# A change to a kernel

A Trainium2 kernel in Tile. Each change is traced through the code before it is run; then its result is given, and at the end why.

## The inputs

The reference program's inputs, by name, type and shape:

~~~text
x: float32 [16, 256, 512]
cond_2048: float32 [16, 512]
L0_cond_Wq: float32 [256, 256]
L0_cond_Wo: float32 [256, 256]
L2_cond_W_ih: float32 [512, 1536]
L2_cond_W_hh: float32 [512, 1536]
L2_cond_b_ih: float32 [1536]
L2_cond_b_hh: float32 [1536]
L3_cond_Wq: float32 [256, 256]
L3_cond_Wk: float32 [256, 256]
L3_cond_Wv: float32 [256, 256]
L3_cond_b: float32 [1]
~~~

## The kernel

This version passes the check below. Parts that the changes do not touch are left out, as marked.

~~~python
from contextlib import ExitStack
import numpy as np
import concourse.bass as bass
import concourse.tile as tile
from concourse import mybir
from concourse._compat import with_exitstack
F32 = mybir.dt.float32
U32 = mybir.dt.uint32
AF = mybir.ActivationFunctionType
ALU = mybir.AluOpType
AX = mybir.AxisListType
PSUM = bass.MemoryType.PSUM
P = 128
NEG = -1e30
B, D, T = 16, 256, 512
H0, DK0, R0 = 8, 32, 64
H3, DK3, R3 = 16, 16, 32
ROOM = 288
TAPS = 16
WIN = 32
PART = 16
EARLY = 4
def host_constants():
    cols, parts, at = {}, [], 0
    def put(name, a):
# ... lines 26 to 29 left out
        parts.append(full)
# ... lines 31 to 70 left out
    sections("3", H3, DK3, R3)
    selC = np.zeros((P, 2, P), np.float32)
    for gp in range(2):
        for r in range(P):
            if r % R3 < DK3:
                selC[r, gp, 64 * gp + DK3 * (r // R3) + r % R3] = 1.0
    put("selC", selC.reshape(P, 2 * P))
    slot, sub = np.arange(P) % R3, np.arange(P) // R3
    extra = [DK3, 0]
    for q in range(2):
        e, mine = extra[q], (slot // DK3 == q)
# ... lines 82 to 86 left out
    gsel = np.zeros((P, P), np.float32)
    for base in (0, 32, 64):
        for j in range(4):
            gsel[base + j, 32 * j : 32 * j + 32] = 1.0
            gsel[base + 4 + j, 32 * j : 32 * j + 32] = 1.0
    put("gsel", gsel)
    return np.concatenate(parts, axis=1), cols
# ... lines 94 to 124 left out
        self.engine, self.dur, self.prio, self.deps, self.takes, self.emit, self.mode, self.calls = engine, dur, prio, deps, takes, emit, mode, calls
        self.frees, self.users, self.end = [], [], None
class Plan:
# ... lines 128 to 133 left out
    def lay(self, places, base):
        self.places, self.base = iter(places), base
    def add(self, engine, dur, after, emit, mode=None, calls=1):
        prio = self.base + next(self.places)
# ... lines 138 to 141 left out
    def order(self):
# ... lines 143 to 147 left out
        at, out, mode = {}, [], None
# ... lines 149 to 152 left out
        def begin(n):
# ... lines 154 to 157 left out
            for res, _ in n.takes:
# ... lines 159 to 165 left out
        while ready:
            starts = [(t, n) for n in ready if (n.engine != "PE" or n is head) and (t := begin(n)) is not None]
            assert starts, "no instruction can go on"
            first = min(t for t, _ in starts)
# ... lines 170 to 174 left out
            for res in {r: 0 for r, _ in n.takes}:
                mine = [s for r, s in n.takes if r is res]
                for slot, i in zip(mine, res.pick(len(mine), t)):
# ... lines 178 to 181 left out
            if n.engine == "PE":
# ... lines 183 to 185 left out
                elif t > busy:
# ... lines 187 to 204 left out
def tile_kernel(ctx: ExitStack, tc: tile.TileContext, x, cond, Wq0, Wo0, W_ih, W_hh, b_ih, b_hh,
# ... lines 206 to 208 left out
    KC = D // P
    NT = T // P
    cpool = ctx.enter_context(tc.tile_pool(name="cpool", bufs=1))
    late, general = cols["late"], cols["general"]
    C = {0: cpool.tile([P, general], F32, tag="consts", name="C")}
    nc.sync.dma_start(out=C[0], in_=consts[:, 0:general])
    def cst(name):
        rows, at, n = cols[name]
        base = max(c for c in (0, general, late) if c <= at)
        return C[base][0:rows, at - base : at - base + n]
    ident = cst("ident")
    condT = cpool.tile([P, NT, B], F32, tag="condT", name="condT")
    posT = cpool.tile([P, NT, B], F32, tag="posT", name="posT")
    keysT = cpool.tile([P, B], F32, tag="keysT", name="keysT")
    tables = [nc.dram_tensor(f"table{b}", (ROOM, D), F32, kind="Internal").ap() for b in range(B)]
    togo = cpool.tile([P, NT, B], U32, tag="togo", name="togo")
    onem_dram = nc.dram_tensor("onem", (B, T), F32, kind="Internal").ap()
    flag = cpool.tile([1, 1], mybir.dt.int32, tag="flag", name="flag")
    xT = cpool.tile([P, NT, B, D], F32, tag="xT", name="xT")
    w3 = ctx.enter_context(tc.tile_pool(name="w3", bufs=1))
    upto_recurrence = ctx.enter_context(ExitStack())
# ... lines 230 to 236 stand in the diff
    def send(b, f):
        one = nc.gpsimd.indirect_dma_start(tables[b], bass.IndirectOffsetOnAxis(togo[:, f, b : b + 1], 0), xT[:, f, b], None,
                                           bounds_check=ROOM - 1, oob_is_err=False)
        others = sent_rows.setdefault(b, [])
        for other in others:
            tc.declare_no_dep(one.ins, other.ins, reason="rows of a table are sent to places that differ")
        others.append(one)
    def fetch_table(b, c0, tile_):
        if c0 == 0:
            got = nc.sync.dma_start(out=tile_[:, 0:2], in_=tables[b][0 : 2 * P].rearrange("(c p) d -> p c d", p=P))
        else:
            got = nc.sync.dma_start(out=tile_[0 : ROOM - 2 * P, 2], in_=tables[b][2 * P : ROOM])
        for one in sent_rows[b]:
            tc.add_manual_dep(got.ins, one.ins.name, mybir.DependencyInfo(mybir.DependencyClass.Sync, mybir.DependencyReason.DATA),
# ... lines 251 to 256 left out
    def load_square(pool, w, name, t=None):
        t = pool.tile([P, KC, D], F32, tag=name, name=name) if t is None else t
        nc.sync.dma_start(out=t, in_=w.rearrange("(oc p) c -> p oc c", p=P))
        return t
    def transposed(psm, wnat, oc, kc, name):
        ps = psm.tile([P, T], F32, tag="psm", name=name)
        nc.tensor.transpose(ps[:, 0:P], wnat[:, oc, kc * P : (kc + 1) * P], ident)
        return ps
    def projection(psm, wnat, flat, padded, R, dk, name):
        if padded is not None:
            nc.vector.memset(padded, 0.0)
        for oc in range(KC):
            for kc in range(KC):
                ps = transposed(psm, wnat, oc, kc, f"{name}t{oc}{kc}")
                if flat is not None:
                    nc.scalar.copy(flat[:, kc, oc * P : (oc + 1) * P], ps[:, 0:P])
                if padded is not None:
                    nh = P // dk
                    dst = padded[:, kc, oc * nh * R : (oc + 1) * nh * R].rearrange("p (h r) -> p h r", r=R)
                    nc.vector.tensor_copy(dst[:, :, 0:dk], ps[:, 0:P].rearrange("p (h i) -> p h i", i=dk))
    ENG = {mybir.EngineType.PE, mybir.EngineType.DVE, mybir.EngineType.Activation, mybir.EngineType.Pool}
    LEAD = 5
    class Attention:
        def __init__(self, es, n, H, dk, R, n_tiles, n_small, homes=None, e_homes=None):
# ... lines 281 to 284 left out
            self.work = es.enter_context(tc.tile_pool(name=f"work{n}", bufs=2))
            pS = es.enter_context(tc.tile_pool(name=f"pS{n}", bufs=1, space=PSUM))
            self.pS = [pS.tile([P, 2, T], F32, tag=f"pS{i}", name=f"pS{n}_{i}") for i in range(n_tiles)]
            self.at = 0
            self.pav = es.enter_context(tc.tile_pool(name=f"pav{n}", bufs=1, space=PSUM))
            self.psm = es.enter_context(tc.tile_pool(name=f"psm{n}", bufs=n_small, space=PSUM))
            hold = es.enter_context(tc.tile_pool(name=f"hold{n}", bufs=1))
# ... lines 292 to 295 left out
            for i in range(2):
                v = hold.tile([P, NT * H * R], F32, tag=f"v{i}", name=f"v{n}_{i}") if homes is None else homes[i]
# ... lines 298 to 301 left out
                m = hold.tile([P, NT * P], F32, tag=f"nm{i}", name=f"nm{n}_{i}") if homes is None else homes[2 + i]
# ... lines 303 to 305 left out
            self.qa, self.ka, self.e, self.acc, self.avs, self.rec = ({} for _ in range(6))
# ... lines 307 to 309 left out
        def small(self, name):
            return self.psm.tile([P, T], F32, tag="psm", name=f"{name}_{self.n}")
# ... lines 312 to 315 left out
        def mask_rows(self, b):
            rows = self.home_rows[0:2] if self.home_rows is not None else self.work.tile([2, T], F32, tag="rows", name=f"rows{self.n}_{b}", bufs=1)
# ... lines 318 to 320 left out
        def mask_k(self, b, rows, selK):
            ps = self.small(f"pmk_{b}")
            nc.tensor.matmul(ps, lhsT=selK, rhs=rows, start=True, stop=True)
            mk = self.home_mk if self.home_mk is not None else self.work.tile([P, T], F32, tag="mk", name=f"mk{self.n}_{b}", bufs=1)
            nc.scalar.activation(mk, ps, AF.Identity, bias=cst("row2" + self.n))
            return mk
        def values(self, b, half, xs, wT):
            v = self.V[b % 2]
            ps = self.small(f"pv_{b}_{half}").rearrange("p (c d) -> p c d", d=D)
# ... lines 330 to 334 left out
            for c in range(2):
                nc.scalar.copy(v[:, 2 * half + c, :, 0 : self.dk], ps[:, c].rearrange("p (h i) -> p h i", i=self.dk))
        def project(self, b, g, xs, w, name):
            ps = self.small(f"p{name}_{b}_{g}")
# ... lines 339 to 342 left out
        def q_tile(self, G):
            self.qa[G] = self.work.tile([P, T], F32, tag="qa", name=f"qa{self.n}_{G}", bufs=3)
            return self.qa[G]
        def k_tile(self, G):
            self.ka[G] = self.work.tile([P, T], F32, tag="ka", name=f"ka{self.n}_{G}", bufs=3)
            return self.ka[G]
        def for_max(self, n, jp):
            G, qc = divmod(n, NT)
# ... lines 351 to 356 left out
        def maximum(self, n, jp, ps):
            G, qc = divmod(n, NT)
            R, at = self.R, 2 * self.R * jp
            dst = self.NM[G % 2][:, qc, at : at + 2 * R].rearrange("p (j r) -> p j r", r=R)
            nc.vector.tensor_reduce(dst[:, :, self.dk + 1 : self.dk + 2].rearrange("p j r -> p (j r)"),
                                    ps, AX.X, ALU.max, negate=True)
        def subtract_max(self, G):
            pn = self.small(f"pn_{G}")
            for qc in range(NT):
                nc.tensor.transpose(pn[:, qc * P : (qc + 1) * P], self.NM[G % 2][:, qc, :], ident)
            nc.vector.tensor_tensor(self.qa[G], self.qa[G], pn, ALU.add)
        def for_exp(self, n, jp):
            G, kc = divmod(n, NT)
# ... lines 370 to 375 left out
        def exponential(self, n, jp, ps):
            if n not in self.e:
                self.e[n] = (self.e_homes[n % 3].rearrange("p (j t) -> p j t", t=T) if self.e_homes else
                             self.work.tile([P, self.J, T], F32, tag="e", name=f"e{self.n}_{n}", bufs=3))
            nc.scalar.activation(self.e[n][:, 2 * jp : 2 * jp + 2, :], ps, AF.Exp)
        def weigh(self, n):
            G, kc = divmod(n, NT)
            b, g = divmod(G, self.G)
            R = self.R
            if kc == 0:
                self.acc[G] = self.pav.tile([P, T], F32, tag="pav", name=f"pav{self.n}_{G}")
# ... lines 387 to 389 left out
            if kc == NT - 1:
                self.avs[G] = self.work.tile([P, T], F32, tag="avs", name=f"avs{self.n}_{G}", bufs=self.G + 3)
                nc.scalar.copy(self.avs[G], self.acc[G])
        def invert(self, b):
            ps = self.small(f"pack_{b}")
            pack = cst("pack" + self.n).rearrange("p (g c) -> p g c", c=32)
# ... lines 396 to 400 left out
            rec = self.work.tile([P, P], F32, tag="rec", name=f"rec{self.n}_{b}", bufs=1)
            nc.vector.reciprocal(rec, ps[:, 0:P])
            self.rec[b] = self.work.tile([P, 4, P], F32, tag="recs", name=f"recs{self.n}_{b}", bufs=1)
            nc.vector.tensor_tensor(self.rec[b], rec.unsqueeze(1).broadcast_to([P, 4, P]),
                                    cst("quarter").unsqueeze(2).broadcast_to([P, 4, P]), ALU.mult)
        def normalize(self, b, g):
            G = b * self.G + g
            ps = self.small(f"back_{G}")
            back = cst("back" + self.n).rearrange("p (g c) -> p g c", c=P)
            nc.tensor.matmul(ps, lhsT=back[:, g], rhs=self.rec[b].rearrange("p q c -> p (q c)"), start=True, stop=True)
            pbs = self.work.tile([P, T], F32, tag="pbs", name=f"pbs{self.n}_{G}", bufs=2)
            nc.scalar.copy(pbs, ps)
            nc.gpsimd.tensor_tensor(self.avs[G], self.avs[G], pbs, ALU.mult)
        def run(self):
            pairs = self.J // 2
            N = self.NG * NT
# ... lines 417 to 419 left out
            lo, hi = min(beats[0], -LEAD), max(beats[-1], N)
            def tasks(n, where):
                for f in self.tasks.pop((n, where), ()):
                    f()
            for n in range(lo, hi + 1):
# ... lines 425 to 438 left out
    def conv(f, k, t0):
        acc, lo = yw[t0 // WIN % 3][:, f], t0 - (TAPS - 1) + k
        nc.vector.scalar_tensor_tensor(acc, xT[:, f, :, lo : lo + WIN], condT[:, f, k : k + 1],
                                       xT[:, f, :, t0 : t0 + WIN] if k == 0 else acc, ALU.mult, ALU.add)
    def early_tiles(pool):
        xs = pool.tile([P, NT, TAPS - 1 + EARLY * PART], F32, tag="early", name="early")
        nc.gpsimd.memset(xs[:, :, 0 : TAPS - 1], 0.0)
        return xs, pool.tile([P, NT, PART, TAPS], F32, tag="products", name="products")
    def early(b, w, xs, products):
        if w == 0:
            yield "POOL", 0.7, lambda: nc.gpsimd.tensor_copy(xs[:, :, TAPS - 1 :], xT[:, :, b, 0 : EARLY * PART])
        a = xs[:, :, w * PART : w * PART + TAPS].unsqueeze(2).broadcast_to([P, NT, PART, TAPS])
# ... lines 451 to 453 left out
        y = yw[w // 2][:, :, b, w % 2 * PART : (w % 2 + 1) * PART]
        yield "DVE", 1.3, lambda: nc.vector.tensor_tensor(products, every, condT.unsqueeze(2).broadcast_to([P, NT, PART, TAPS]), ALU.mult)
        yield "DVE", 1.3, lambda: nc.vector.tensor_reduce(y, products, AX.X, ALU.add)
        yield "DVE", 0.2, lambda: nc.vector.tensor_tensor(y, y, xs[:, :, TAPS - 1 + w * PART : TAPS - 1 + (w + 1) * PART], ALU.add)
    w0 = upto_recurrence.enter_context(tc.tile_pool(name="w0", bufs=1))
    wqT = w0.tile([P, KC, D], F32, tag="wqT", name="wqT")
    woT = w0.tile([P, KC, D], F32, tag="woT", name="woT")
    with tc.tile_pool(name="setup0", bufs=1) as sp, tc.tile_pool(name="psetup0", bufs=2, space=PSUM) as pss:
# ... lines 462 to 466 left out
        projection(pss, load_square(sp, Wq0, "wq0nat"), wqT, None, R0, DK0, "wq0")
        projection(pss, load_square(sp, Wo0, "wo0nat"), woT, None, R0, DK0, "wo0")
# ... lines 469 to 482 left out
        ps = pss.tile([P, T], F32, tag="psm", name="pgood")
# ... lines 484 to 490 left out
        ps = pss.tile([P, T], F32, tag="psm", name="places")
        for f in range(NT):
            for f2 in range(f + 1):
                nc.tensor.matmul(ps[:, f * B : (f + 1) * B], lhsT=cst("upto" if f2 == f else "ones"),
                                 rhs=condT[:, f2, :], start=(f2 == 0), stop=(f2 == f))
        flat = posT.rearrange("p f b -> p (f b)")
        nc.vector.tensor_tensor(flat, ps[:, 0 : NT * B], condT.rearrange("p f b -> p (f b)"), ALU.mult)
        nc.vector.tensor_scalar(flat, flat, -1.0, None, ALU.add)
        for f in range(NT):
            nc.tensor.matmul(ps[:, NT * B : NT * B + B], lhsT=cst("ones"), rhs=condT[:, f, :],
                             start=(f == 0), stop=(f == NT - 1))
        nc.vector.tensor_copy(keysT, ps[:, NT * B : NT * B + B])
    nc.vector.memset(gbias, 0.0)
    GATE_R, GATE_Z, GATE_N = 0, 1, 2
# ... lines 505 to 511 stand in the diff
        with ExitStack() as es:
            wp = es.enter_context(tc.tile_pool(name="w0", bufs=1))
            room2 = whh.rearrange("p a b -> p (a b)")
            homes2 = [room2[:, i * KC * T : (i + 1) * KC * T] for i in range(6)]
            C[general] = wp.tile([P, late - general], F32, tag="consts0", name="C0")
            nc.sync.dma_start(out=C[general], in_=consts[:, general:late])
            C[late] = wp.tile([P, 4], F32, tag="quarter", name="C0q")
            nc.sync.dma_start(out=C[late], in_=consts[:, late : late + 4])
            def load_x(b):
                xb = homes2[b % 3].rearrange("p (k t) -> p k t", t=T)
                nc.sync.dma_start(out=xb, in_=x[b].rearrange("(kc p) t -> p kc t", p=P))
                return xb
            G0 = H0 * R0 // P
            wqP = wp.tile([P, KC, H0 * R0], F32, tag="wqP", name="wqP")
# ... lines 526 to 530 left out
            with tc.tile_pool(name="setupG", bufs=1) as sp, tc.tile_pool(name="psetupG", bufs=2, space=PSUM) as pss:
# ... lines 532 to 536 left out
                for dc in range(KC):
                    flat = wonat[:, dc].rearrange("p h r -> p (h r)")
                    for g in range(G0):
                        ps = pss.tile([P, T], F32, tag="psm", name=f"wo0t{dc}{g}")
                        nc.tensor.transpose(ps[:, 0:P], flat[:, g * P : (g + 1) * P], ident)
                        nc.vector.tensor_copy(woP[:, g, dc * P : (dc + 1) * P], ps[:, 0:P])
            xs = {b: load_x(b) for b in range(3)}
            room, V0 = wih.rearrange("p a b -> p (a b)"), NT * H0 * R0
            homes = [room[:, i * V0 : (i + 1) * V0] for i in range(2)] + [room[:, 2 * V0 + i * T : 2 * V0 + (i + 1) * T] for i in range(4)]
            at = Attention(es, "0", H0, DK0, R0, 2, 3, homes, homes2[3:])
            tiles = early_tiles(wp)
            masks = {}
            def masks0(b):
                rows = at.mask_rows(b)
                mk = at.mask_k(b, rows, cst("selK0"))
                ps = at.small(f"pmq_{b}")
                nc.tensor.matmul(ps, lhsT=cst("selQ0"), rhs=rows, start=True, stop=True)
                mq = at.work.tile([P, T], F32, tag="mq", name=f"mq_{b}", bufs=1)
                nc.scalar.copy(mq, ps)
                masks[b] = (mk, mq)
            def project0(b, g):
                mk, mq = masks[b]
                ps = at.project(b, g, xs[b], wqP, "q")
                G = b * at.G + g
                nc.vector.scalar_tensor_tensor(at.q_tile(G), ps, cst("rows0"), mq, ALU.add, ALU.mult)
                nc.vector.scalar_tensor_tensor(at.k_tile(G), ps, cst("rows0"), mk, ALU.add, ALU.mult)
            def finish0(b, j):
                ps = at.small(f"po0_{b}_{j}")
# ... lines 565 to 570 left out
                nc.scalar.copy(xT[:, j, b], ps[:, 0:D])
                if j == NT - 1:
                    for w in range(EARLY if b < B - 1 else 1):
                        for _, _, f in early(b, w, *tiles):
# ... lines 575 to 593 left out
        load_rows(wih, W_ih)
        load_rows(whh, W_hh)
    def attend0_together():
        with ExitStack() as es:
            work = es.enter_context(tc.tile_pool(name="workA", bufs=1))
            pp = es.enter_context(tc.tile_pool(name="psumA", bufs=1, space=PSUM))
# ... lines 600 to 624 left out
            def tiles(name, n, shape, space=work):
                return plan.slots(n), [space.tile(shape, F32, tag=f"{name}{i}", name=f"{name}A{i}") for i in range(n)]
            J, R, NK, TAILK = 4, DK0, 3, ROOM - 2 * P
            GQ = H0 // J
            room, room2, taken = wih.rearrange("p a b -> p (a b)"), whh.rearrange("p a b -> p (a b)"), [0]
            def homes(n, *shape):
                size, lo = int(np.prod(shape)), taken[0]
                taken[0] += n * size
                made = [room2[:, lo + i * size : lo + (i + 1) * size] for i in range(n)]
# ... lines 634 to 662 left out
            ocs, OC = tiles("oc", 1, [P, NK, D])
# ... lines 664 to 668 left out
            def wide(to, left, right, start, stop):
                n = left.shape[1]
                for r in range(0, n, R):
                    nc.tensor.matmul(to[r : min(n, r + R)], lhsT=left[:, r : min(n, r + R)], rhs=right, start=start, stop=stop, skip_group_check=True)
# ... lines 673 to 680 left out
            def gather(b, g0):
# ... lines 682 to 688 left out
                for half in range(2):
# ... lines 690 to 697 left out
                    c = plan.add("ACT", 0.6, [m], lambda half=half, sm=sm: nc.scalar.copy(
# ... lines 699 to 715 left out
                for kc in range(KC):
# ... lines 717 to 722 left out
                    c = plan.add("ACT", 0.41, [m] + means, lambda kc=kc, sm=sm: nc.scalar.copy(XC[xc.i][:, kc, 0:ROOM], SM[:, sm.i][:, 0:ROOM]))
# ... lines 724 to 727 left out
                for g in range(GQ):
# ... lines 729 to 736 left out
                    c = plan.add("ACT", 0.4, [m], lambda sm=sm, k=k: nc.scalar.copy(K[k.i], SM[:, sm.i][:, 0 : ROOM + 1]))
                    d = plan.add("DVE", 0.29, [c], lambda k=k, kt=kt: nc.vector.tensor_tensor(
                        KT[kt.i].rearrange("p (j t) -> p j t", t=TAILK), K[k.i][:, 2 * P : ROOM].unsqueeze(1).broadcast_to([P, J, TAILK]),
                        cst("block4").unsqueeze(2).broadcast_to([P, J, TAILK]), ALU.mult))
# ... lines 741 to 744 left out
                for part in range(2):
                    sm = banks.new()
                    def turn(part=part, sm=sm):
                        for c in range(2) if part == 0 else [2]:
                            for g in range(GQ):
                                _, k, kt = heads[g][:3]
                                src = K[k.i][:, c * P : (c + 1) * P] if c < 2 else KT[kt.i]
                                nc.tensor.transpose(SM[:, sm.i][:, (c % 2) * D + g * P : (c % 2) * D + (g + 1) * P], src, ident)
# ... lines 753 to 755 left out
                    c = plan.add("ACT", 0.6 if part == 0 else 0.38, [m], lambda part=part, sm=sm: nc.scalar.copy(
# ... lines 757 to 760 left out
                n = plan.add("POOL", 0.7, [us.take(u)], lambda: nc.gpsimd.tensor_scalar(
                    U[u.i], cst("key"), keysT[:, b : b + 1], None, ALU.is_lt))
                return v, heads, v_done + [n], turned, u
            def group(g, b, gn, head, v, v_done, turned, cx, opened, u):
# ... lines 765 to 768 left out
                for qc in range(2):
                    st = [banks.new() for _ in range(J)]
# ... lines 771 to 776 left out
                    for jp in range(2):
                        def most(qc=qc, jp=jp, st=st):
                            for lo, some in together_in(st, jp):
                                nc.vector.tensor_reduce(NM[nm.i][:, qc, lo : lo + len(some)], SM[:, some[0] : some[-1] + 1, 0:ROOM], AX.X, ALU.max, negate=True)
# ... lines 781 to 801 left out
                scored, es, done = [], [], []
                for kc in (2, 0, 1):
                    home, e = (es_, e3s)[kc == 2], (es_, e3s)[kc == 2].new()
                    st = [banks.new() for _ in range(J)] if kc < 2 else [tail]
                    es.append((home, e))
                    def scores(kc=kc, st=st):
                        if kc == 2:
                            wide(SM[:, tail.i, 0:ROOM], cst("ones4"), NR[nr.i], False, True)
                            return
                        for own in (True, False):
                            for j in range(J):
                                r = slice(R * j, R * j + R)
                                nc.tensor.matmul(SM[:, st[j].i, 0:ROOM], lhsT=K[k.i][r, kc * P : (kc + 1) * P] if own else cst("ones")[r],
# ... lines 815 to 819 left out
                    for jp in range(2 if kc < 2 else 1):
                        def exponential(jp=jp, st=st, e=e, kc=kc):
# ... lines 822 to 824 left out
                            for lo, some in together_in(st, jp):
                                nc.scalar.activation(E[e.i][:, lo : lo + len(some)], SM[:, some[0] : some[-1] + 1, 0:ROOM], AF.Exp)
# ... lines 827 to 832 left out
                def weigh():
                    for kc in range(NK):
                        for to in (acc, total):
                            if kc == 2:
                                wide(SM[:, to.i, 0:ROOM], V[v.i][:, 2, g * P : (g + 1) * P] if to is acc else U[u.i][:, 2 * R :], E3[es[0][1].i], False, True)
                                continue
                            for j in range(J):
                                r = slice(R * j, R * j + R)
                                left = V[v.i][:, kc, g * P + r.start : g * P + r.stop] if to is acc else U[u.i][:, kc * R : (kc + 1) * R]
                                nc.tensor.matmul(SM[r, to.i, 0:ROOM], lhsT=left, rhs=E[es[kc + 1][1].i][:, j], start=(kc == 0), stop=False, skip_group_check=True)
                last = plan.add("PE", 2.88, done + v_done + [banks.take(acc), banks.take(total)], weigh, mode="c32")
                for home, e in es:
# ... lines 845 to 848 left out
                summed = plan.add("ACT", 0.41, [last, tots.take(tot)], lambda: nc.scalar.copy(TOT[tot.i], SM[:, total.i, 0:ROOM]))
                banks.free(total, summed)
                d = plan.add("DVE", 0.1, [k_done, opened], lambda: nc.vector.tensor_copy(CX[cx.i][:, g, ROOM:], K[k.i][:, ROOM:]))
                c = plan.add("ACT", 0.41, [last, d], lambda: nc.scalar.copy(CX[cx.i][:, g, 0:ROOM], SM[:, acc.i, 0:ROOM]))
# ... lines 853 to 892 left out
            def finish(b, g0, cx, done):
                plan.lay(PLACES["finish"], g0)
                oc, made, put, products = ocs.new(), [], [], []
                for part in range(2):
# ... lines 897 to 902 left out
                    m = plan.add("PE", 1.71 if part == 0 else 0.86, done + [banks.take(sm)] + ([] if part else [ocs.take(oc)]) + made, product, mode="c32")
                    products.append(m)
                    c = plan.add("ACT", 0.6 if part == 0 else 0.38, [m], lambda part=part, sm=sm: nc.scalar.copy(
                        OC[oc.i][:, 0:2].rearrange("p c d -> p (c d)") if part == 0 else OC[oc.i][0 : TAILK + 1, 2],
# ... lines 907 to 909 left out
                    put.append(plan.add("SP", 3.0, [c], lambda part=part: nc.sync.dma_start(
                        out=results[b][0 : 2 * P].rearrange("(c p) d -> p c d", p=P) if part == 0 else results[b][2 * P :],
                        in_=OC[oc.i][:, 0:2] if part == 0 else OC[oc.i][0 : TAILK + 1, 2])))
                cs.free(cx, *products)
                ocs.free(oc, *put)
# ... lines 915 to 928 left out
            def weights(g0, weighed, put):
                plan.lay(PLACES["weights"], g0)
                for t, w, after in ((wih, W_ih, weighed), (whh, W_hh, weighed + put)):
# ... lines 932 to 951 left out
        attend0_together()
    with cmp.Else():
        attend0_all()
    C[late] = w3.tile([P, consts.shape[1] - late], F32, tag="consts3", name="C3")
    nc.sync.dma_start(out=C[late], in_=consts[:, late:])
    wq3T = w3.tile([P, KC, D], F32, tag="wq3T", name="wq3T")
    wk3T = w3.tile([P, KC, D], F32, tag="wk3T", name="wk3T")
    wv3T = w3.tile([P, KC, D], F32, tag="wv3T", name="wv3T")
    b3_sb = w3.tile([P, 1], F32, tag="b3", name="b3_sb")
    nc.sync.dma_start(out=b3_sb, in_=b3.rearrange("(o n) -> o n", o=1).broadcast_to([P, 1]))
    top = w3.tile([P, 2], F32, tag="top", name="top")
    for q in range(2):
        nc.vector.scalar_tensor_tensor(top[:, q : q + 1], cst(f"oneC{q}"), b3_sb, cst(f"maxC{q}"), ALU.mult, ALU.add)
    with ExitStack() as es:
        gp = es.enter_context(tc.tile_pool(name="gru", bufs=2))
# ... lines 967 to 993 stand in the diff
                turned[p] = gp.tile([P, NT, PART, B], F32, tag="turned", name=f"turned_{p}")
            if kc == 0:
                turned["ps"] = psw.tile([P, T], F32, tag="psm", name=f"pt_{p}_{fo}")
            ps = turned["ps"][:, 0 : PART * B]
            for j in range(4):
                nc.tensor.matmul(ps[32 * j : 32 * j + 32], lhsT=wih[:, kc, 2 * T + fo * P + 32 * j : 2 * T + fo * P + 32 * j + 32],
                                 rhs=parts[p][:, kc].rearrange("p s b -> p (s b)"), start=(kc == 0), stop=(kc == NT - 1))
            if kc == NT - 1:
                nc.scalar.activation(turned[p][:, fo].rearrange("p s b -> p (s b)"), ps, AF.Identity, bias=nbias[:, fo : fo + 1])
        def state_part(slot, ps, g):
            for f in range(NT):
                for j in range(4):
                    nc.tensor.matmul(ps[32 * j : 32 * j + 32].rearrange("p (f i) -> p f i", i=32), lhsT=slot[:, f],
                                     rhs=gates(whh, f, j)[:, g], start=False, stop=(f == NT - 1), skip_group_check=True)
        def add_part(p, q):
            dst = xT[:, :, :, p * PART + q : (p + 1) * PART : 2]
# ... lines 1010 to 1018 stand in the diff
                return tl.rearrange("p (f r) -> p f r", r=2 * B)[:, :, B * (t % 2) : B * (t % 2) + B]
            def sbuf(name, shape):
                return gp.tile(shape, F32, tag=name, name=f"{name}_{t}")
            r, rT, hT, zT = (sbuf(n, [P, P]) for n in ("r", "rT", "hT", "zT"))
            rn, pre, nn, omz, d, m = (sbuf(n, [P, NT, B]) for n in ("rn", "pre", "nn", "omz", "d", "m"))
            state_part(slot, pr, GATE_R)
            nc.scalar.activation(r, pr, AF.Sigmoid)
            nc.vector.transpose(rT, r)
            state_part(slot, pn, GATE_N)
            nc.vector.transpose(hT, pn)
            nc.vector.tensor_tensor(rn, mine(hT), mine(rT), ALU.mult)
            nc.vector.tensor_tensor(pre, rn, turned[t // PART][:, :, t % PART], ALU.add)
            state_part(slot, pz, GATE_Z)
            nc.scalar.activation(nn, pre, AF.Tanh)
            halves = [slice(h * NT // 2, (h + 1) * NT // 2) for h in range(2)]
            for h in range(2):
                nc.vector.transpose(zT[:, h * P // 2 : (h + 1) * P // 2], pz[:, h * P // 2 : (h + 1) * P // 2])
            for f in halves:
                nc.scalar.activation(omz[:, f], mine(zT)[:, f], AF.Sigmoid, scale=-1.0)
            nc.vector.tensor_tensor(d, nn, before, ALU.subtract)
            for f in halves:
                nc.vector.tensor_tensor(m[:, f], d[:, f], omz[:, f], ALU.mult)
                nc.vector.tensor_tensor(after[:, f], m[:, f], before[:, f], ALU.add)
# ... lines 1042 to 1047 stand in the diff
        products = room[:, NT * n : NT * (n + PART * TAPS)].rearrange("p (f s k) -> p f s k", f=NT, k=TAPS)
        with tc.manual_schedule(engines=ENG):
            nc.scalar.activation(gp.tile([P, NT], F32, tag="table", name="table", bufs=1), nbias, AF.Sigmoid)
            nc.gpsimd.tensor_copy(xs[:, :, TAPS - 1 :], xT[:, :, B - 1, 0 : EARLY * PART])
            for w in range(1, EARLY):
                for _, _, f in early(B - 1, w, xs, products):
                    f()
            for t in hist:
# ... lines 1056 to 1070 stand in the diff
                take(1, f)
            for t in range(D):
# ... lines 1073 to 1096 stand in the diff
    def attend_all():
        with ExitStack() as es:
            hv = es.enter_context(tc.tile_pool(name="hv", bufs=1))
            homes = [hv.tile([P, NT * H3 * R3], F32, tag=f"hv{i}", name=f"hv{i}") for i in range(2)]
            homes += [wih[:, i, 0 : NT * P] for i in range(2)] + [wih[:, 0, NT * P : NT * P + T]]
            room = whh.rearrange("p a b -> p (a b)")
            at3 = Attention(es, "3", H3, DK3, R3, 3, 1, homes, [room[:, i * 4 * T : (i + 1) * 4 * T] for i in range(3)])
            xs3, mks = {}, {}
            wq3P = wih[:, 2, 0 : KC * H3 * R3].rearrange("p (c n) -> p c n", c=KC)
            wk3P = wih[:, 3, 0 : KC * H3 * R3].rearrange("p (c n) -> p c n", c=KC)
            selK3 = at3.work.tile([2, P], F32, tag="selK3", name="selK3", bufs=1)
            nc.vector.scalar_tensor_tensor(selK3, cst("selA3"), b3_sb[0:2], cst("selK3"), ALU.mult, ALU.add)
            for flat, padded in ((wq3T, wq3P), (wk3T, wk3P)):
                nc.vector.memset(padded, 0.0)
                for kc in range(KC):
                    nc.vector.tensor_copy(padded[:, kc].rearrange("p (h r) -> p h r", r=R3)[:, :, 0:DK3],
                                          flat[:, kc].rearrange("p (h i) -> p h i", i=DK3))
            def turn3(b, kc):
                if kc == 0:
                    xs3[b] = at3.work.tile([P, KC, T], F32, tag="x3", name=f"x3_{b}", bufs=3)
                ps = at3.small(f"px3_{b}_{kc}")
# ... lines 1118 to 1122 left out
            def query3(b, g):
                ps = at3.project(b, g, xs3[b], wq3P, "q")
                nc.scalar.activation(at3.q_tile(b * at3.G + g), ps, AF.Identity, bias=cst("row13"), scale=0.25)
            def key3(b, g):
                ps = at3.project(b, g, xs3[b], wk3P, "k")
                nc.vector.scalar_tensor_tensor(at3.k_tile(b * at3.G + g), ps, cst("rows3"), mks[b], ALU.add, ALU.mult)
            selC = cst("selC")
            def finish3(b, half):
                ps = at3.small(f"po3_{b}_{half}")
# ... lines 1132 to 1134 left out
                o = at3.work.tile([P, T], F32, tag="o", name=f"o_{b}_{half}")
                nc.vector.tensor_tensor(o, xs3[b][:, half, :], ps, ALU.add)
                nc.sync.dma_start(out=out[b, half * P : (half + 1) * P, :], in_=o)
            for b in range(B):
# ... lines 1139 to 1145 left out
                at3.put(o - 5, "end", lambda b=b: at3.values(b, 0, xs3[b], wv3T))
                at3.put(o - 1, "end", lambda b=b: at3.values(b, 1, xs3[b], wv3T))
# ... lines 1148 to 1154 left out
    def attend_together():
        with ExitStack() as es:
            work = es.enter_context(tc.tile_pool(name="workC", bufs=1))
            pp = es.enter_context(tc.tile_pool(name="psumC", bufs=1, space=PSUM))
# ... lines 1159 to 1176 left out
            def tiles(name, n, shape, space=work):
                return plan.slots(n), [space.tile(shape, F32, tag=f"{name}{i}", name=f"{name}C{i}") for i in range(n)]
            NK, G, TAILK = 3, H3 * R3 // P, ROOM - 2 * P
            room = whh.rearrange("p a b -> p (a b)")
            V = [room[:, i * NK * H3 * R3 : (i + 1) * NK * H3 * R3].rearrange("p (c h r) -> p c h r", c=NK, r=R3) for i in range(2)]
            V3 = [t[:, 2].rearrange("p (m q s) r -> p m q s r", m=2, q=2) for t in V]
            E = [wih.rearrange("p a b -> p (a b)")[:, i * 4 * T : (i + 1) * 4 * T].rearrange("p (j t) -> p j t", t=T) for i in range(3)]
# ... lines 1184 to 1188 left out
            ms, NM = tiles("nm", 2, [P, NT, R3])
            mts, MT = tiles("mt", 2, [P, NT, R3])
            as_, A = tiles("a", 7, [P, T])
            x3s, X3 = plan.slots(3), [room[:, 2 * NK * H3 * R3 + i * KC * T : 2 * NK * H3 * R3 + (i + 1) * KC * T].rearrange("p (k t) -> p k t", t=T) for i in range(3)]
# ... lines 1193 to 1206 left out
            def wide(to, left, right, start, stop):
                for j in range(P // R3):
                    nc.tensor.matmul(to[R3 * j : R3 * j + R3], lhsT=left[:, R3 * j : R3 * j + R3], rhs=right, start=start, stop=stop)
            for i in range(2):
                nc.gpsimd.memset(V[i], 0.0)
                for q, e in ((0, DK3), (1, 0)):
                    nc.gpsimd.memset(V[i][:, 0:2, q::2, e : e + 1], 1.0)
                    for j in range(4):
                        nc.gpsimd.memset(V3[i][R3 * j : R3 * j + R3, :, q, j, e : e + 1], 1.0)
                nc.gpsimd.memset(NM[i], 0.0)
                nc.gpsimd.memset(XS[i], 0.0)
            def gather(b, g0):
                plan.lay(PLACES["gather"], g0)
                ub, mk, t, xk, x3, v = us.new(), mks.new(), ts_.new(), xks.new(), x3s.new(), vs.new()
                n = plan.add("DVE", 0.4, [us.take(ub)], lambda: nc.vector.tensor_scalar(
                    UB[ub.i], cst("iota")[:, 0:ROOM], keysT[:, b : b + 1], NEG, ALU.is_ge, ALU.mult))
                for q in range(2):
                    n = plan.add("DVE", 0.4, [n] + ([mks.take(mk)] if q == 0 else []), lambda q=q: nc.vector.tensor_scalar(
                        MK[mk.i][:, q], UB[ub.i], cst(f"oneC{q}"), top[:, q : q + 1], ALU.mult, ALU.add))
# ... lines 1226 to 1233 left out
                for kc in range(KC):
# ... lines 1235 to 1239 left out
                    c = plan.add("ACT", 0.38, [m],
                                 lambda kc=kc, sm=sm: nc.scalar.copy(XK[xk.i][:, kc, 0 : 2 * P], SM[:, sm.i][:, 0 : 2 * P]))
                    c = plan.add("ACT", 0.3, [c],
                                 lambda kc=kc, sm=sm: nc.scalar.copy(
# ... lines 1244 to 1259 left out
                for c0 in range(0, NK, 2):
                    sm = banks.new()
                    some = range(c0, min(c0 + 2, NK))
                    def values(some=some, sm=sm, c0=c0):
                        for c in some:
                            for kc in range(KC):
                                wide(SM[:, sm.i][:, (c - c0) * D : (c - c0 + 1) * D],
                                     XK[xk.i][:, kc, c * P : c * P + P], wv3T[:, kc], kc == 0, kc == KC - 1)
                    m = plan.add("PE", 0.853 * len(some), moved + v_done + [banks.take(sm)] + ([] if c0 else [vs.take(v)]), values, mode="c32")
                    products.append(m)
                    for c in some:
                        def spread(c=c, sm=sm, c0=c0):
                            src = SM[:, sm.i][:, (c - c0) * D : (c - c0 + 1) * D]
                            if c < 2:
                                dst = V[v.i][:, c].rearrange("p (h q) r -> p h (q r)", q=2).rearrange("p h (m i) -> p h m i", i=DK3)
                                nc.scalar.copy(dst[:, :, 0::3], src.rearrange("p (h m i) -> p h m i", m=2, i=DK3))
                                return
                            src = src.rearrange("p (m s q i) -> p m s q i", m=2, q=2, i=DK3)
                            for j in range(4):
                                r = slice(R3 * j, R3 * j + R3)
                                dst = V3[v.i][r, :, :, j, 0:DK3]
                                steps = [list(d) for d in dst.ap]
                                steps[2][0] += DK3
                                nc.scalar.copy(bass.AP(tensor=dst.tensor, offset=dst.offset, ap=steps), src[r, :, j])
# ... lines 1284 to 1287 left out
            def heads(b, hp, g0, mk, xk, x3, moved, turned, made):
                plan.lay(PLACES["heads"], g0 + 2 * hp)
                done = [[], []]
                qt, kt = [qs.new() for _ in range(2)], [ks.new() for _ in range(2)]
                for w, x_, X_, deps, name, n, dur in ((wq3T, x3, X3, turned, "q", T, 1.706), (wk3T, xk, XK, moved + [made], "k", ROOM, 0.963)):
# ... lines 1293 to 1297 left out
                    for q in range(2):
                        if name == "q":
                            c = plan.add("ACT", 0.74, [m], lambda q=q, sm=sm: nc.scalar.activation(
                                Q[qt[q].i], SM[:, sm.i], AF.Identity, bias=cst(f"oneC{q}"), scale=cst(f"scaleC{q}")))
                        else:
                            c = plan.add("DVE", 0.5, [m], lambda q=q, sm=sm: nc.vector.scalar_tensor_tensor(
                                K[kt[q].i][:, 0:ROOM], SM[:, sm.i][:, 0:ROOM], cst(f"headC{q}"), MK[mk.i][:, q], ALU.mult, ALU.add))
# ... lines 1305 to 1307 left out
                for q in range(2):
                    def diagonal(q=q):
                        k = K[kt[q].i]
                        nc.vector.tensor_tensor(k[:, ROOM:].rearrange("p (j k) -> p j k", j=4),
                                                k[:, 2 * P : ROOM].unsqueeze(1).broadcast_to([P, 4, TAILK]),
                                                cst("quarter").unsqueeze(2).broadcast_to([P, 4, TAILK]), ALU.mult)
                    done[q].append(plan.add("DVE", 0.3, [done[q][-1]], diagonal))
                return qt, kt, done, m, last
            def group(g, b, gn, qt, kt, ready, v, v_done):
                plan.lay(PLACES["group"], gn)
                q, R, J = g % 2, R3, P // R3
                nm, mt, e_at = ms.new(), mts.new(), [DK3, 0][q]
                maxed, first = [], []
                for qc in range(NT):
                    st = [banks.new() for _ in range(J)]
# ... lines 1323 to 1328 left out
                    for jp in range(2):
                        def most(qc=qc, jp=jp, st=st):
                            for lo, some in together_in(st, jp):
                                nc.vector.tensor_reduce(NM[nm.i][:, qc, lo : lo + len(some)], SM[:, some[0] : some[-1] + 1, 0:ROOM], AX.X, ALU.max, negate=True)
# ... lines 1333 to 1346 left out
                for kc in range(NK):
                    home, e, st = (es_, e3s)[kc == 2], (es_, e3s)[kc == 2].new(), [banks.new() for _ in range(J if kc < 2 else 1)]
# ... lines 1349 to 1359 left out
                    for jp in range(2 if kc < 2 else 1):
                        def exponential(jp=jp, st=st, e=e, kc=kc):
# ... lines 1362 to 1364 left out
                            for lo, some in together_in(st, jp):
                                nc.scalar.activation(E[e.i][:, lo : lo + len(some)], SM[:, some[0] : some[-1] + 1], AF.Exp)
# ... lines 1367 to 1388 left out
                c = plan.add("ACT", 0.6, [last, as_.take(a)], lambda: nc.scalar.copy(A[a.i], SM[:, acc.i]))
                banks.free(acc, c)
                return a, c, last
            def finish(b, g0, a, done, x3):
# ... lines 1393 to 1396 left out
                for g in range(G):
                    e = [DK3, 0][g % 2]
                    out_.append(plan.add("SP", 2.2, [done[g]] + before, lambda g=g, e=e: nc.sync.dma_start(
                        out=direct.rearrange("(m j q) t -> m q j t", m=2, q=2)[g // 2, g % 2], in_=A[a[g].i][e::R3])))
# ... lines 1401 to 1472 left out
~~~

## The check

Each version is built for the chip and then run in the instruction-level simulator with its race detector on. The run must end, and the outputs must be finite and agree with the reference within bounds. A version can fail by a data race, a semaphore race, a deadlock, NaN or inf, wrong values, a read of memory that it has not written, or a refusal by the build. The simulator fills memory that was never written with NaN and refuses most reads of bytes that still belong to an earlier tile. Tile gives a tile its slot at its first write; tiles of one tag take their slots in the order in which the code first writes them, while other ready work may be reordered; a deadlock over slots is found when the kernel is built.

## Change 1, to the kernel above

~~~diff
--- before.py
+++ after.py
@@ -230,7 +230,7 @@
     ypool = upto_recurrence.enter_context(tc.tile_pool(name="ypool", bufs=1))
     yw = [ypool.tile([P, NT, B, WIN], F32, tag=f"yw{i}", name=f"yw{i}") for i in range(2)]
     whh = cpool.tile([P, NT, 3 * T], F32, tag="whh", name="whh")
-    gbias = cpool.tile([72, P], F32, tag="gbias", name="gbias")
+    gbias = cpool.tile([72, 3 * P], F32, tag="gbias", name="gbias")
     nbias = cpool.tile([P, NT], F32, tag="nbias", name="nbias")
     wih = cpool.tile([P, NT, 3 * T], F32, tag="wih", name="wih")
     sent_rows = {}
@@ -505,7 +505,7 @@
     bi = b_ih.rearrange("(g f j i) -> g j f i", g=3, f=NT, i=32)
     bh = b_hh.rearrange("(g f j i) -> g j f i", g=3, f=NT, i=32)
     for at_row, src, g in ((0, bi, GATE_R), (4, bh, GATE_R), (36, bh, GATE_N), (64, bi, GATE_Z), (68, bh, GATE_Z)):
-        nc.sync.dma_start(out=gbias[at_row : at_row + 4].rearrange("r (f i) -> r f i", i=32), in_=src[g])
+        nc.sync.dma_start(out=gbias[at_row : at_row + 4, g * P : (g + 1) * P].rearrange("r (f i) -> r f i", i=32), in_=src[g])
     nc.sync.dma_start(out=nbias, in_=b_ih[2 * T : 3 * T].rearrange("(f p) -> p f", p=P))
     together = nc.values_load(flag[0:1, 0:1], min_val=0, max_val=1)
     def attend0_all():
@@ -967,27 +967,30 @@
         gw = es.enter_context(tc.tile_pool(name="gruw", bufs=1))
         psg = es.enter_context(tc.tile_pool(name="psg", bufs=1, space=PSUM))
         psw = es.enter_context(tc.tile_pool(name="psw", bufs=2, space=PSUM))
+        pst = es.enter_context(tc.tile_pool(name="pst", bufs=1, space=PSUM))
         yw.append(gw.tile([P, NT, B, WIN], F32, tag="yw2", name="yw2"))
         hist = [gw.tile([P, PART, NT, 2 * B], F32, tag=f"hist{i}", name=f"hist{i}") for i in range(2)]
         def state(t):
             slot = hist[t // PART % 2][:, t % PART]
             at_col = B * ((t + 1) % 2)
             return slot[:, :, at_col : at_col + B], slot
-        sets = [[psg.tile([P, P], F32, tag=f"{n}{i}", name=f"p{n}{i}") for n in "rnz"] for i in range(2)]
-        bias = gw.tile([P, 3, P], F32, tag="bias", name="bias")
+        sets = [psg.tile([P, T], F32, tag=f"set{i}", name=f"set{i}") for i in range(2)]
+        bias = gw.tile([P, 3 * P], F32, tag="bias", name="bias")
         def gates(w, f, j):
             return w[:, f].rearrange("p (g c j i) -> p g j c i", g=3, c=NT, i=32)[:, :, j]
+        def bank(k, g):
+            return sets[k % 2][:, g * P : (g + 1) * P]
         def take(p, f):
             if f == 0:
                 parts[p] = gp.tile([P, NT, PART, B], F32, tag="xw", name=f"xw_{p}", bufs=3)
             lo = p % 2 * PART
-            nc.scalar.copy(parts[p][:, f], yw[p // 2 % 3][:, f, :, lo : lo + PART].rearrange("p b s -> p s b"))
-        def input_part(k, f, g):
+            (nc.scalar.copy if p < 2 else nc.gpsimd.tensor_copy)(parts[p][:, f], yw[p // 2 % 3][:, f, :, lo : lo + PART].rearrange("p b s -> p s b"))
+        def input_part(k, f):
             xw, s0 = parts[2 * k // PART], 2 * k % PART
             x2 = xw[:, f, s0 : s0 + 2].rearrange("p s b -> p (s b)")
             for j in range(4):
-                nc.tensor.matmul(sets[k % 2][0 if g == GATE_R else 2][32 * j : 32 * j + 32].rearrange("p (f i) -> p f i", i=32),
-                                 lhsT=x2, rhs=gates(wih, f, j)[:, g], start=False, stop=False, skip_group_check=True)
+                nc.tensor.matmul(sets[k % 2][32 * j : 32 * j + 32, 0 : 2 * P].rearrange("p (g f i) -> p g f i", g=2, i=32),
+                                 lhsT=x2, rhs=gates(wih, f, j)[:, 0:2], start=False, stop=False, skip_group_check=True)
         def turned_part(p, q):
             fo, kc = divmod(q, NT)
             if q == 0:
@@ -1010,9 +1013,9 @@
             at_col = B * ((q + 1) % 2)
             src = hist[p % 2][:, q::2, :, at_col : at_col + B].rearrange("p s f b -> p f b s")
             lo = p % 2 * PART
-            nc.vector.tensor_tensor(dst, yw[p // 2 % 3][:, :, :, lo + q : lo + PART : 2], src, ALU.add)
+            nc.gpsimd.tensor_tensor(dst, yw[p // 2 % 3][:, :, :, lo + q : lo + PART : 2], src, ALU.add)
         def step(t):
-            pr, pn, pz = sets[t // 2 % 2]
+            pr, pz, pn = (bank(t // 2, g) for g in (GATE_R, GATE_Z, GATE_N))
             before, slot = state(t - 1)
             after, _ = state(t)
             def mine(tl):
@@ -1042,6 +1045,8 @@
         wnats = [load_square(gw, w, n + "nat", t) for w, n, t in ((Wq3, "wq3", wqT), (Wk3, "wk3", woT), (Wv3, "wv3", None))]
         taps = [(f, k, w * WIN) for w in range(EARLY // 2, D // WIN) for f in range(NT) for k in range(TAPS)]
         parts, turned, added = {}, {}, 0
+        turns = [(wnat, flat, oc, kc, f"{name}t{oc}{kc}") for wnat, flat, name in zip(wnats, (wq3T, wk3T, wv3T), ("wq3", "wk3", "wv3"))
+                 for oc in range(KC) for kc in range(KC)]
         n = TAPS - 1 + EARLY * PART
         room = yw[2].rearrange("p f b s -> p (f b s)")
         xs = room[:, 0 : NT * n].rearrange("p (f s) -> p f s", f=NT)
@@ -1056,15 +1061,12 @@
                 nc.gpsimd.memset(t, 0.0)
             nc.vector.tensor_copy(hist[1][:, PART - 1, :, 0:B], condT)
             for k in range(2):
-                for ps, base in zip(sets[k], (0, 32, 64)):
-                    nc.tensor.matmul(ps, lhsT=cst("gsel")[base : base + 8], rhs=gbias[base : base + 8], start=True, stop=True)
-            for i, ps in enumerate(sets[0]):
-                nc.scalar.copy(bias[:, i], ps)
+                nc.tensor.matmul(sets[k][:, 0 : 3 * P], lhsT=cst("gsel")[0:72], rhs=gbias, start=True, stop=True)
+            nc.scalar.copy(bias, sets[0][:, 0 : 3 * P])
             for f in range(NT):
                 take(0, f)
-            xparts = [(f, g) for f in range(NT) for g in (GATE_R, GATE_Z)]
-            for f, g in xparts:
-                input_part(0, f, g)
+            for f in range(NT):
+                input_part(0, f)
             for q in range(PART):
                 turned_part(0, q)
             for f in range(NT):
@@ -1073,24 +1075,23 @@
                 step(t)
                 p, q = divmod(t, PART)
                 if t + 2 < D:
-                    for f, g in xparts[4 * (t % 2) : 4 * (t % 2) + 4]:
-                        input_part(t // 2 + 1, f, g)
+                    for f in range(2 * (t % 2), 2 * (t % 2) + 2):
+                        input_part(t // 2 + 1, f)
                     if t % 2:
-                        for i, ps in enumerate(sets[t // 2 % 2]):
-                            nc.scalar.copy(ps, bias[:, i])
+                        nc.scalar.copy(sets[t // 2 % 2][:, 0 : 3 * P], bias)
                 if p + 1 < D // PART:
                     turned_part(p + 1, q)
                 if p + 2 < D // PART and q >= 12:
                     take(p + 2, q - 12)
-                for _ in range(2):
-                    if added // 2 < p:
-                        add_part(*divmod(added, 2))
-                        added += 1
-                    elif taps:
+                while added // 2 < p:
+                    add_part(*divmod(added, 2))
+                    added += 1
+                for _ in range(2 if t % WIN > 1 or not t else 0):
+                    if taps:
                         conv(*taps.pop(0))
-                if t == 8:
-                    for wnat, flat, name in zip(wnats, (wq3T, wk3T, wv3T), ("wq3", "wk3", "wv3")):
-                        projection(psw, wnat, flat, None, R3, DK3, name)
+                if t >= 8 and t % 2 == 0 and turns:
+                    wnat, flat, oc, kc, name = turns.pop(0)
+                    nc.scalar.copy(flat[:, kc, oc * P : (oc + 1) * P], transposed(pst, wnat, oc, kc, name)[:, 0:P])
             for q in range(2):
                 add_part(D // PART - 1, q)
     upto_recurrence.close()
~~~

### Trace

**1. Diff, hunk by hunk.**
- `gbias` widens from [72, 128] to [72, 384].
- The five bias DMAs land in columns `g * P : (g + 1) * P`.
- New PSUM pool `pst`, bufs=1. Six gate tiles become two [P, 512] tiles `set0` and `set1`. `bias` becomes [P, 384], and `bank(k, g)` slices a set.
- `take` goes to GpSimd for p >= 2. `input_part` does R and Z in one 256-column matmul.
- `add_part` goes from DVE to GpSimd.
- `step` slices pr, pz, pn out of one bank.
- `turns` lists 12 transposes.
- Bias setup is one K=72 matmul per set. The input loops go over f only.
- Main loop: one bias reset copy, `add_part` in a `while`, two taps except at t%32 in {0, 1} (t=0 keeps its two), and one weight transpose on even t from 8.

**2. Bias matmul.** Are all 72 contracted rows written? `nc.vector.memset(gbias, 0.0)` covers the whole widened tile before the DMAs. `gsel` has ones only in rows 0-7, 32-39 and 64-71. R columns 0:128 hold data only in rows 0-7, Z columns 128:256 only in rows 64-71, and N columns 256:384 only in rows 36-39. Each output column block therefore sums exactly its own gate; rows 32-35 add zero. `gbias[at:at+4, 128 columns]` rearranged gives [4, 4, 32], which matches `src[g]` as (j, f, i). Output is 384 fp32 = 1536 bytes, inside one 2 KiB bank.

**3. PSUM space.** psg 2 + psw 2 + pst 1 = 5 banks, against 6 + 2 = 8 before. SBUF grows by 1 KiB per partition in `gbias`. The total cannot be formed, because the pools of the together branches are largely left out.

**4. Written bits with three gates in one bank.** The Trainium skill's PSUM page says that a first matmul clears the bits of the whole bank over its quadrants. Does a gate lose another's sum? The only start=True matmul into a set is the setup one, over all 384 columns and all four quadrants, before any input. Every later one, in `input_part` and `state_part`, has `start=False`. The ACT reset leaves the bits set, so matmuls add onto the copied bias. No second clear exists in the printed lines.

**5. Shape of `input_part`.** `gates(wih, f, j)` is [P, 3, 4, 32] over (g, c, i); `[:, 0:2]` gives R and Z with steps 512, 128, 1. The output `0 : 2 * P` splits to (2, 4, 32), column g*128 + f*32 + i. That agrees with `bank(k, 0)` and `bank(k, 1)`, and with the inner (f i) layout `state_part` uses. N is `bank(k, 2)`, and `step` unpacks in the order R, Z, N as pr, pz, pn. 256 moving columns are within 512.

**6. Input and reset schedule.** Before the loop all four f go into set 0 for k=0. At t=0, f=0,1 go to set 1 and at t=1, f=2,3; t=1 then resets set 0. t=2,3 fill set 0 for k=2. Middle: t=101 completes k=51 in set 1 and resets set 0, then t=102 starts k=52 in set 0. Last: t=253 completes k=127, used by t=254 and 255. No reset falls between an input and its use.

**7. Bank conflict.** Could PE write pn while ACT reads pr in the same bank? Program order is `state_part(pr)`, sigmoid, `state_part(pn)`, DVE transpose of pn, `state_part(pz)`, DVE transposes of pz, and the ACT reset at odd t. All are slices of one tile, `sets[t // 2 % 2]`. Tile tracks dependencies per bank within a tensor and serialises two engines there, so PE's pn waits for the sigmoid and pz waits for hT's read. Each dependency points backwards in program order, so this costs time without forming a cycle. `manual_schedule` is not described as switching off tracking.

**8. GpSimd operands.** `take` reads yw and writes `parts`; `add_part` reads yw and hist and writes xT. All are SBUF, with at most three free dims. The yw and hist values that they read come from DVE, so Tile orders them with semaphores. Each Q7 core keeps its own partitions, and no operation crosses partitions.

**9. Tap count.** There are 6 windows of 64 taps, 384 in all. By t=31, 62 are done (t=0 and t=2..31); then 60 per 32 steps: 122, 182, 242, 302, 362. Window w finishes at t = 34, 68, 102, 136, 170, 204 for w=2..7.
`take(2w, f)` falls at t=32w-20+f: 44, 76, 108, 140, 172, 204. For w=7, f=0 at t=204 needs 336 taps and 382 are done before it. f=3 at t=207 needs 384, done at 204. No part is read before its convolution.

**10. Overwriting yw.** Window w starts on `yw[w % 3]` at t=35 for w=3, while `add_part(1)` is issued at t=32. For w=4: 69 against 64; w=5: 103 against 96; w=6: 137 against 128; w=7: 171 against 160. Takes of the old window are earlier still. Window 2 uses yw[2], whose `room` scratch is consumed before the loop.

**11. Overwriting xT.** `conv` of window w reads from 32w-15, that is part 2w-1, which `add_part(2w-1)` replaces at t=32w. Finishes against that: 34/64, 68/96, 102/128, 136/160, 170/192, 204/224. Every tap precedes its overwrite by at least 20 steps, and Tile turns that order into a wait from DVE to Pool.

**12. hist.** At t=16 both halves of part 0 are added; hist[0] is next written at t=32. At t=240 part 14 is added, and part 15 follows the loop. The `while` drains exactly two per new p.

**13. Slots.** `xw` has three buffers. At t=16p+12 `take(p+2)` needs the slot of parts[p-1], whose last reader was before t=16p, so reuse cannot form a cycle.

**14. Weight transposes.** Twelve turns run at t=8, 10, ..., 30. Each allocates `psm` in pst, transposes, and is copied out in the same trip, so one buffer suffices. They write the same `flat[:, kc, oc * P ...]` that `projection` wrote, before `upto_recurrence.close()` and before the attention readers.

**15. Weighing.** No fault follows from a printed line. The riskiest new access is PE writing one gate while ACT or DVE reads another in the same bank; it is closed by those slices coming from one tile, `sets[k % 2][:, g * P : (g + 1) * P]`, with bank-level dependencies. The next risk is the tap pacing, closed by the counts in steps 9 to 11. What remains is the unseen space total and how the check treats groups left open with `skip_group_check=True` beside a read in the same bank. The forecast is a pass.

Verdict before the run: it passes the check (chance of passing: 85 in 100).

### Result

The version passed the check. It also gave the right result on a Trainium2 chip.

## Why change 1 passed

A near version failed with a data race:

~~~text
PsumBankConflict: PSUM bank conflict (core 0): PE WRITE(set0_9725) and the earlier PE WRITE(set0_9725) both use PSUM bank 0, partitions 0-31, and nothing orders them: the earlier instruction is PE instruction #2716 and engine PE is only synchronized with PE instructions through #2715. PSUM collision: two Tensor Engine matmuls from different row tiles (stationary operands at SBUF partitions 0 and 32, tiling mode 32x128) write the same PSUM bank quadrant (partitions 0-127 and 0-127) without ordering. The PE array runs different row tiles of one tiling mode concurrently; on trn2 this is NRT error 1004 (PSUM_COLLISION) at 4 or more fp32 columns per matmul and silently wrong sums at 1-2 columns.
[cut]
~~~

From that version to this one:

~~~diff
--- before.py
+++ after.py
@@ -231,5 +231,5 @@
     yw = [ypool.tile([P, NT, B, WIN], F32, tag=f"yw{i}", name=f"yw{i}") for i in range(2)]
     whh = cpool.tile([P, NT, 3 * T], F32, tag="whh", name="whh")
-    gbias = cpool.tile([72, P], F32, tag="gbias", name="gbias")
+    gbias = cpool.tile([72, 3 * P], F32, tag="gbias", name="gbias")
     nbias = cpool.tile([P, NT], F32, tag="nbias", name="nbias")
     wih = cpool.tile([P, NT, 3 * T], F32, tag="wih", name="wih")
@@ -506,5 +506,5 @@
     bh = b_hh.rearrange("(g f j i) -> g j f i", g=3, f=NT, i=32)
     for at_row, src, g in ((0, bi, GATE_R), (4, bh, GATE_R), (36, bh, GATE_N), (64, bi, GATE_Z), (68, bh, GATE_Z)):
-        nc.sync.dma_start(out=gbias[at_row : at_row + 4].rearrange("r (f i) -> r f i", i=32), in_=src[g])
+        nc.sync.dma_start(out=gbias[at_row : at_row + 4, g * P : (g + 1) * P].rearrange("r (f i) -> r f i", i=32), in_=src[g])
     nc.sync.dma_start(out=nbias, in_=b_ih[2 * T : 3 * T].rearrange("(f p) -> p f", p=P))
     together = nc.values_load(flag[0:1, 0:1], min_val=0, max_val=1)
@@ -1062,6 +1062,5 @@
             nc.vector.tensor_copy(hist[1][:, PART - 1, :, 0:B], condT)
             for k in range(2):
-                for g, base in ((GATE_R, 0), (GATE_N, 32), (GATE_Z, 64)):
-                    nc.tensor.matmul(bank(k, g), lhsT=cst("gsel")[base : base + 8], rhs=gbias[base : base + 8], start=True, stop=True)
+                nc.tensor.matmul(sets[k][:, 0 : 3 * P], lhsT=cst("gsel")[0:72], rhs=gbias, start=True, stop=True)
             nc.scalar.copy(bias, sets[0][:, 0 : 3 * P])
             for f in range(NT):
@@ -1085,8 +1084,8 @@
                 if p + 2 < D // PART and q >= 12:
                     take(p + 2, q - 12)
-                if added // 2 < p:
+                while added // 2 < p:
                     add_part(*divmod(added, 2))
                     added += 1
-                for _ in range(2):
+                for _ in range(2 if t % WIN > 1 or not t else 0):
                     if taps:
                         conv(*taps.pop(0))
~~~

The easiest place to break was the bias seed of the merged gate bank. The near version issues three matmuls with `lhsT=cst("gsel")[base : base + 8]`, at bases 0, 32 and 64, into slices `bank(k, g)` of one set. Its message names the stationary operands at partitions 0 and 32, which are likely the R and N seeds. The rule is in the message and in the Trainium skill's PSUM page: different row tiles may not write one bank together, and queue order does not separate them. Before the change each gate had its own tile, so its own bank.

Here one matmul, `lhsT=cst("gsel")[0:72], rhs=gbias`, contracts all 72 rows. The widened, zeroed `gbias` and `g * P : (g + 1) * P` keep each gate in its columns. It also leaves one `start=True` per bank, where the near version's later starts would have cleared earlier gates' written bits (not run).

A second near-version fault is likely, not run. With two taps every step, 64 are done by t=31, so t=32 starts window 3 in `yw[0]`, while `add_part(1, 1)` reads it at t=33. The `while` and `t % WIN > 1` prevent this.

The trace in hindsight. The forecast was right. Steps 2 and 4 decided it, by finding one K=72 matmul and one `start=True` per bank. Steps 9 and 10 also close the window reuse: recounting gives finishes at 34, 68, 102, 136, 170 and 204, and `add_part` at 32 before window 3 starts at 35. The gap is that no step asked whether matmuls of different row tiles share a bank; step 7 weighed only PE against ACT and DVE. Step 3's SBUF total rested on left-out lines, and the result settles it, along with step 15's doubt over open groups beside a read in the same bank.

To carry over. When PSUM tiles are merged into one bank, list the start partition of every stationary operand that writes it, since row tiles of one tiling mode that were safe in separate banks collide there when they write the same quadrant without ordering, and count the `start=True` matmuls. When add and tap pacing changes, recount the first write to each reused window against its last read.
